# A change to a kernel

A Trainium2 kernel in raw Bass. Each change is traced through the code before it is run; then its result is given, and at the end why.

## The reference

~~~python
import numpy as np
import jax
import jax.numpy as jnp
def _softmax(x, axis=-1):
    return jax.nn.softmax(x, axis=axis)
def _gelu(x):
    return jax.nn.gelu(x, approximate=True)
def _silu(x):
    return jax.nn.silu(x)
def _sigmoid(x):
    return jax.nn.sigmoid(x)
def _layernorm(x, axis=-1, eps=1e-05):
    m = jnp.mean(x, axis=axis, keepdims=True)
    v = jnp.var(x, axis=axis, keepdims=True)
    return (x - m) / jnp.sqrt(v + eps)
def _scatter_add(tgt, idx, src, axis=0):
    return tgt.at[idx].add(src)
def _segment_sum(src, seg, n):
    return jax.ops.segment_sum(src, seg, n)
kernel_name = 'mk_prb_d1_jaxref_r8_5bf8eb'
def setup_inputs(seed: int=0):
    np.random.seed(seed)
    _w = jnp.asarray
    def _L0_attn_setup():
        import jax, jax.numpy as jnp
        import numpy as np
        import math
        HIDDEN = 256
        NUM_HEADS = 16
        HEAD_SIZE = HIDDEN // NUM_HEADS
        BATCH = 2
        SEQ = 256
        key = jax.random.key(seed)
        k_x, k_wq, k_bq, k_wo, k_bo = jax.random.split(key, 5)
        scale_in = 1.0 / math.sqrt(HIDDEN)
        return {'x': jax.random.normal(k_x, (BATCH, SEQ, HIDDEN), dtype=jnp.float32), 'Wqkv': jax.random.normal(k_wq, (HIDDEN, 3 * HIDDEN), dtype=jnp.float32) * scale_in, 'bqkv': jax.random.normal(k_bq, (3 * HIDDEN,), dtype=jnp.float32) * 0.01, 'Wo': jax.random.normal(k_wo, (HIDDEN, HIDDEN), dtype=jnp.float32) * scale_in, 'bo': jax.random.normal(k_bo, (HIDDEN,), dtype=jnp.float32) * 0.01}
    _L0_attn_in = _L0_attn_setup()
    def _L0_ffn_setup():
        import jax, jax.numpy as jnp
        import numpy as np
        _FP8_DTYPE = jnp.float8_e4m3fn
        _FP8_MAX = 448.0
        key = jax.random.key(seed)
        k_x, k_w = jax.random.split(key)
        B, S, IN, OUT = (2, 1024, 256, 256)
        x = jax.random.normal(k_x, (B, S, IN), dtype=jnp.float32)
        w_f32 = jax.random.normal(k_w, (OUT, IN), dtype=jnp.float32) * 0.02
        weight = w_f32.astype(_FP8_DTYPE)
        weight_scale = jnp.asarray(1.5, dtype=jnp.float32)
        input_scale = jnp.asarray(0.75, dtype=jnp.bfloat16)
        return {'x': x, 'weight': weight, 'weight_scale': weight_scale, 'input_scale': input_scale}
    _L0_ffn_in = _L0_ffn_setup()
    _d = {'L0_attn_x': _L0_attn_in['x'], 'L0_attn_Wqkv': _L0_attn_in['Wqkv'], 'L0_attn_bqkv': _L0_attn_in['bqkv'], 'L0_attn_Wo': _L0_attn_in['Wo'], 'L0_attn_bo': _L0_attn_in['bo'], 'L0_ffn_weight': _L0_ffn_in['weight'], 'L0_ffn_weight_scale': _L0_ffn_in['weight_scale'], 'L0_ffn_input_scale': _L0_ffn_in['input_scale']}
    _x0 = _d['L0_attn_x']
    _d['L0_attn_x'] = jax.random.normal(jax.random.fold_in(jax.random.key(seed), 1), (8, 256, 256), dtype=_x0.dtype)
    del _x0
    return _d
def reference(L0_attn_x, L0_attn_Wqkv, L0_attn_bqkv, L0_attn_Wo, L0_attn_bo, L0_ffn_weight, L0_ffn_weight_scale, L0_ffn_input_scale):
    def _L0_attn_ref(x, Wqkv, bqkv, Wo, bo):
        import jax, jax.numpy as jnp
        import numpy as np
        import math
        HIDDEN = 256
        NUM_HEADS = 16
        HEAD_SIZE = HIDDEN // NUM_HEADS
        BATCH = 2
        SEQ = 256
        b, s, _ = x.shape
        kqv = x @ Wqkv + bqkv
        kqv = kqv.reshape(b, s, 3, NUM_HEADS, HEAD_SIZE)
        q = kqv[:, :, 0]
        k = kqv[:, :, 1]
        v = kqv[:, :, 2]
        scores = jnp.einsum('bsnh,btnh->bnst', k, q) / math.sqrt(HEAD_SIZE)
        ones = jnp.ones_like(scores)
        scores = jnp.triu(scores) + -10000.0 * jnp.tril(ones, k=-1)
        attn = jax.nn.softmax(scores, axis=2)
        out = jnp.einsum('bnkq,bknh->bqnh', attn, v)
        out = out.reshape(b, s, NUM_HEADS * HEAD_SIZE)
        return out @ Wo + bo
    def _L0_ffn_ref(x, weight, weight_scale, input_scale):
        import jax, jax.numpy as jnp
        import numpy as np
        _FP8_DTYPE = jnp.float8_e4m3fn
        _FP8_MAX = 448.0
        orig_dtype = x.dtype
        w = weight.astype(orig_dtype) * weight_scale.astype(orig_dtype)
        s_f32 = input_scale.astype(jnp.float32)
        x_scaled = x.astype(jnp.float32) / s_f32
        x_fp8 = jnp.clip(x_scaled, -_FP8_MAX, _FP8_MAX).astype(_FP8_DTYPE)
        x_qdq = x_fp8.astype(orig_dtype) * s_f32.astype(orig_dtype)
        return jnp.einsum('bsi,oi->bso', x_qdq, w)
    x = L0_attn_x
    xn = _layernorm(x, axis=-1)
    x = x + _L0_attn_ref(xn, L0_attn_Wqkv, L0_attn_bqkv, L0_attn_Wo, L0_attn_bo) + _L0_ffn_ref(xn, L0_ffn_weight, L0_ffn_weight_scale, L0_ffn_input_scale)
    return x
_drawn_inputs = setup_inputs
def setup_inputs(seed=0):
    import zlib
    import numpy as np
    out = dict(_drawn_inputs(seed))
    spreads = {}
    factors = {'L0_attn_bqkv': 5.51, 'L0_attn_bo': 6.672}
    for name, (base, spread) in spreads.items():
        noise = np.random.default_rng([zlib.crc32(name.encode()), seed]).standard_normal(out[name].shape)
        drawn = base * np.exp(spread * noise) if base else spread * noise
        out[name] = jnp.asarray(drawn.astype(out[name].dtype))
    for name, factor in factors.items():
        out[name] = (out[name] * factor).astype(out[name].dtype)
    return out
~~~

## The kernel

This version passes the check below. Parts that the changes do not touch are left out, as marked.

~~~python
from contextlib import ExitStack
import concourse.bass as bass
from concourse import mybir
ALU = mybir.AluOpType
ACT = mybir.ActivationFunctionType
AX_X = mybir.AxisListType.X
BF16 = mybir.dt.bfloat16
FP16 = mybir.dt.float16
F32 = mybir.dt.float32
I32 = mybir.dt.int32
U8 = mybir.dt.uint8
U16 = mybir.dt.uint16
P = 128
B = 8
S = 256
D = 256
H = 16
HD = D // H
TB = S // P
KT = D // P
HALF = H // 2
SLOTS = 6
EPS = 1e-5
SCALE = HD ** -0.5
MASKED = -10000.0 / SCALE
FP8_MAX = 448.0
PARTS = 3
Q_BLOCKS = (0, 0, 1, 2)
K_BLOCKS = (2, 1, 0, 0)
RUN = 3 * HD
PROD = 2 * RUN
Q_READ = 112
ROW_MAX = PROD
ROW_MASK = PROD + PARTS
MB = 5
MASK_ROWS = -(-P // MB)
K_SOFT = PROD + PARTS
K_MAX = ROW_MASK + MASK_ROWS
G = 2.0 ** 24
MASK_C = 16.0
NVC = HD + 1
USES = {
# ... lines 43 to 45 left out
EARLY = B - 2
USES_BEFORE = {"A": [("k", 0), ("k", 1)], "B": [("xT", 0), ("q", 0), ("xT", 1), ("q", 1), ("v", 0)]}
FIRST, LAST = -1, B + 1
LOOP = range(2, 6)
class Step:
    def __init__(self, n, like):
        self.n, self.like, self.par = n, like, like % 2
    def has(self, off):
        return 0 <= self.like + off < B
    def uses(self, bank):
        uses = [(who, off) for who, off in USES[bank]
                if self.has(off) and (who, self.like + off) not in USES_BEFORE[bank]]
        if bank == "A" and self.like == EARLY:
            uses.insert(uses.index(("proj", -1)), ("max_early", 1))
        if bank == "A" and self.like == EARLY + 1:
            uses.remove(("max_h1", 0))
        return uses
    def does(self, name):
        return name in [who for bank in "AB" for who, _ in self.uses(bank)]
    def use_before(self, bank, name):
        uses = self.uses(bank)
        at = [who for who, _ in uses].index(name)
        if at:
            return uses[at - 1][0], self.n + uses[at - 1][1]
        for back in range(1, self.like - FIRST + 1):
            uses = Step(self.n, self.like - back).uses(bank)
            if uses:
                return uses[-1][0], self.n - back + uses[-1][1]
        return USES_BEFORE[bank][-1]
def all_steps(eng, run):
    for n in range(FIRST, LOOP.start):
        run(Step(n, n))
    with eng.Fori(0, len(LOOP) // 2) as turn:
        n = turn * 2 + LOOP.start
        run(Step(n, LOOP.start))
        run(Step(n + 1, LOOP.start + 1))
    for n in range(LOOP.stop, LAST + 1):
        run(Step(n, n))
def wait(eng, sem, value, passed=None):
    if not isinstance(value, int) or value > 0:
        eng.wait_ge(sem, value)
        if not isinstance(value, int) and passed is not None:
            eng.sem_inc(passed, 1)
def build(nc, x, wqkv, bqkv, wo, bo, w8, w8_scale, in_scale, out):
    ctx = ExitStack()
    with ctx:
        def sb(name, shape, dt=F32):
            return ctx.enter_context(nc.sbuf_tensor(name, shape, dt))
        def psum(name, shape, dt=F32):
            return ctx.enter_context(nc.psum_tensor(name, shape, dt))
        def sem(name):
            return ctx.enter_context(nc.semaphore(name))
        ident = sb("ident", [P, P])
        ident_bf = sb("ident_bf", [P, P], BF16)
# ... lines 100 to 106 left out
        wo_sb = sb("wo_sb", [P, KT, D])
# ... lines 108 to 126 left out
        NT = B * TB
# ... lines 128 to 145 left out
        parts = {qk: sb(f"{qk}_parts", [P, 2, PARTS, KT, S], BF16) for qk in "qk"}
        rest = {qk: sb(f"{qk}_rest", [P, KT, S]) for qk in "qk"}
        q_stack = sb("q_stack", [P, 2, H, S], BF16)
        k_stack = sb("k_stack", [P, 2, H, S], BF16)
        v_sb = sb("v_sb", [P, 2, TB, H, 32])
# ... lines 151 to 153 left out
        neg_parts = sb("neg_parts", [P, 2, TB, PARTS, HALF], BF16)
        e_arg = sb("e_arg", [P, 2, TB, HALF])
        e_sb = sb("e_sb", [P, 2, 2, TB, HALF])
        max_rows = sb("max_rows", [PARTS * HALF, 2, S], BF16)
# ... lines 158 to 163 left out
        oT = sb("oT", [P, KT, S])
        xb = sb("xb", [P, TB, D])
        y1 = sb("y1", [P, 2, TB, D])
        y = sb("y", [P, 2, TB, D])
        q_rows = HD * len(Q_BLOCKS) + Q_READ - PROD
        scratch = {qk: nc.dram_tensor(f"{qk}_scratch", (2, 2, rows, HALF, S), BF16, kind="Internal").ap()
                   for qk, rows in (("q", q_rows), ("k", HD * len(K_BLOCKS)))}
        ps1 = psum("ps1", [P, 1024])
        ps2 = psum("ps2", [P, 1024])
        pso = psum("pso", [P, 2, 2, S])
        bank = {"A": psum("bankA", [P, 512]), "B": psum("bankB", [P, 512])}
        AT = {"q": (0, 1, 2), "k": (2, 1, 0)}
# ... lines 176 to 178 left out
        passed = sem("passed")
# ... lines 180 to 185 left out
        v_ones_ready = sem("v_ones_ready")
# ... lines 187 to 192 left out
        part1_ready, rest_ready = sem("part1_ready"), sem("rest_ready")
        part2_ready, split_ready = sem("part2_ready"), sem("split_ready")
        spilled = [sem(f"{qk}_spilled") for qk in "qk"]
# ... lines 196 to 198 left out
        neg_step, max_mm, max_rows_ready = sem("neg_step"), sem("max_mm"), sem("max_rows_ready")
# ... lines 200 to 204 left out
        oT_mm, oT_ready = sem("oT_mm"), sem("oT_ready")
        quant_dve, quant_pool = sem("quant_dve"), sem("quant_pool")
        ffn_mm, xb_ready, y1_ready = sem("ffn_mm"), sem("xb_ready"), sem("y1_ready")
        proj_mm, y_ready = sem("proj_mm"), sem("y_ready")
        out_landed = [sem(f"out_landed{p}") for p in range(2)]
        read = {"xT": (xT_ready, 1, 1), "q": (rest_ready, 2, 1), "k": (rest_ready, 2, 2),
                "v": (v_ready, 1, 1), "max_h0": (max_rows_ready, 2, 1), "max_h1": (max_rows_ready, 2, 2),
                "max_early": (max_rows_ready, 2, 2),
                "suffix0": (masked_ready, 2, 1), "suffix1": (masked_ready, 2, 2),
                "o0": (norm_step, 6, 1), "o1": (norm_step, 6, 4),
                "norm_o0": (oT_ready, 2, 1), "norm_o1": (oT_ready, 2, 2),
                "ffn": (y1_ready, 1, 1), "proj": (y_ready, 1, 1)}
        STACK_DMAS = 4
        SPILL_DMAS = 4
        MASK_DMAS = 8
        CONSTS = 3
        X_GROUPS = ((0, TB), (TB, 2 * TB), (2 * TB, B * TB))
        x_tok = x.rearrange("b (t p) d -> p (b t) d", p=P)
        block = ctx.enter_context(nc.Block())
        @block.sync
        def _(sp):
            for par in range(2):
                sp.sem_inc(out_landed[par], 16)
            def load_x(g):
                lo, hi = X_GROUPS[g]
                sp.dma_start(x_all[:, lo:hi, :], x_tok[:, lo:hi, :]).then_inc(x_landed[g], 16)
# ... lines 231 to 235 left out
            for t, src in ((in_scale_bf[:], in_scale.partition_broadcast(P)),
                           (w8_scale_f[:], w8_scale.partition_broadcast(P)),
                           (w8_raw[:], w8.bitcast(U8).rearrange("(k p) n -> p k n", p=P))):
                sp.dma_start(t, src).then_inc(ffn_landed, 16)
            sp.dma_start(wqkv_sb[:, :, 2 * D:], w_in[:, :, 2 * D:]).then_inc(wv_landed, 16)
            sp.dma_start(bv_all[:], bqkv[2 * D:3 * D].partition_broadcast(P)).then_inc(wv_landed, 16)
            load_x(2)
            sp.dma_start(bo_all[:], bo.partition_broadcast(P)).then_inc(proj_landed, 16)
            sp.dma_start(wo_sb[:], wo.rearrange("(k p) n -> p k n", p=P)).then_inc(proj_landed, 16)
            again = Q_READ - ROW_MAX
            sp.wait_ge(const_ready, CONSTS)
# ... lines 247 to 268 left out
            def stack(b, par, half):
                wait(sp, ph2_mm, SLOTS * (b - 2) + 3 * half + 3, passed)
                heads = slice(HALF * half, HALF * half + HALF)
                for j, (stack_sb, qk, runs) in enumerate(((q_stack, "q", ((0, 0, RUN), (RUN, HD, Q_READ - RUN))),
                                                          (k_stack, "k", ((0, HD, RUN), (RUN, 0, RUN))))):
                    wait(sp, spilled[j], 16 * SPILL_DMAS * (b + 1), passed)
                    for to, at, rows in runs:
                        sp.dma_start(stack_sb[to:to + rows, par, heads, :],
                                     scratch[qk][par, half, at:at + rows]).then_inc(stack_landed[half], 16)
            def max_to_stack(b, par, half):
                wait(sp, max_rows_ready, 2 * b + half + 1, passed)
                sp.dma_start(q_stack[ROW_MAX:ROW_MASK, par, HALF * half:HALF * half + HALF, :],
                             max_rows[:, half, :]).then_inc(max_landed[half], 16)
# ... lines 282 to 310 left out
        def _(pool):
            steps = [0]
            def link(ins):
                steps[0] += 1
                ins.then_inc(pool_chain, 1)
                pool.wait_ge(pool_chain, steps[0])
# ... lines 317 to 321 left out
            link(pool.affine_select(out=ident[:], in_=ident[:], compare_op=ALU.not_equal, fill=1.0,
                                    base=0, pattern=[[-1, P]], channel_multiplier=1))
            pool.tensor_copy(ident_bf[:], ident[:]).then_inc(const_ready, 1)
            link(pool.memset(fixed_k[0:PARTS], 1.0))
            link(pool.affine_select(out=fixed_q[:], in_=fixed_q[:], compare_op=ALU.is_ge, fill=G,
# ... lines 327 to 339 left out
            pool.affine_select(out=neg_floor[:, TB - 1], in_=neg_floor[:, TB - 1], compare_op=ALU.not_equal,
                               fill=3.0e38, base=-(P - 1), pattern=[[0, HALF]],
                               channel_multiplier=1).then_inc(floor_ready, 1)
            pool.wait_ge(floor_ready, 1)
            def causal(b, i):
                c = SLOTS * b + i
                wait(pool, exp_done, c + 1, passed)
                pr = probs[:, i % 2, :]
                if i % 3 < 2:
                    v, heads = pr.rearrange("p (h t) -> p h t", h=4)[:, :, 0:P], 4
                else:
                    v, heads = pr.rearrange("p (h t) -> p h t", h=HALF), HALF
                pool.affine_select(out=v, in_=v, compare_op=ALU.is_ge, fill=0.0, base=0,
                                   pattern=[[0, heads], [1, P]], channel_multiplier=-1).then_inc(causal_done, 1)
            def split(b, par, qk):
                j = "qk".index(qk)
                pt, r = parts[qk], rest[qk]
                wait(pool, rest_ready, 2 * b + j + 1, passed)
                pool.tensor_scalar(pt[:, par, AT[qk][1]], r[:], 1.0, 1.0, ALU.mult, ALU.mult).then_inc(part2_ready, 1)
                wait(pool, part2_ready, 2 * b + j + 1, passed)
                pool.tensor_tensor(pt[:, par, AT[qk][2]], r[:], pt[:, par, AT[qk][1]], ALU.subtract).then_inc(split_ready, 1)
            def round_x(b, par):
                wait(pool, quant_dve, 4 * b + 4, passed)
                pool.tensor_tensor(x_sum[:], x_clip[:, par], x_big[:, par], ALU.add).then_inc(quant_pool, 1)
                wait(pool, quant_pool, 2 * b + 1, passed)
                wait(pool, ffn_mm, b - 1, passed)
                pool.tensor_tensor(xq[:, par], x_sum[:], x_big[:, par], ALU.subtract).then_inc(quant_pool, 1)
            def residual(b):
                wait(pool, y1_ready, b, passed)
                pool.tensor_tensor(xb[:], x_all[:, bass.ds(TB * b, TB), :],
                                   out_bias[:].unsqueeze(1).to_broadcast([P, TB, D]),
                                   ALU.add).then_inc(xb_ready, 1)
            def run(st):
# ... lines 373 to 377 left out
                        round_x(0, 0)
                    causal(n, 2)
                if st.does("xT"):
                    split(n + 2, p, "q")
                if st.does("xT"):
                    split(n + 2, p, "k")
                if st.has(0):
                    causal(n, 3)
                if st.has(1) and st.like > FIRST:
# ... lines 387 to 390 left out
                    residual(n + 1)
                if st.has(0):
                    causal(n, 5)
            for b in range(2):
                split(b, b, "q")
                split(b, b, "k")
            pool.wait_ge(out_bias_ready, 1)
            for g in range(3):
                pool.wait_ge(x_landed[g], 16)
# ... lines 400 to 402 left out
        def _(act):
            def square_roots(g):
                lo, hi = X_GROUPS[g]
                act.wait_ge(init_dve, 2 * g + 1)
                act.activation(std[:, lo:hi], var_eps[:, lo:hi], ACT.Sqrt).then_inc(std_ready, 1)
            def exponentials(st, b, i):
                c = SLOTS * b + i
                act.wait_ge(ph2_mm, c + 1)
                wait(act, pv_mm, c - 1)
                ps = ps1 if st.like == B - 1 and i % 2 else ps2
                act.activation(probs[:, i % 2, :], ps[:], ACT.Exp, scale=SCALE).then_inc(exp_done, 1)
            def part1(b, par, qk, bk):
                j = "qk".index(qk)
                act.wait_ge((q_mm, k_mm)[j], b + 1)
                wait(act, spilled[j], 16 * SPILL_DMAS * (b - 1))
                for half in range(2):
                    ins = act.activation(parts[qk][:, par, AT[qk][0], half, :], bank[bk][:, half * S:half * S + S],
                                         ACT.Identity, bias=bqk_col[:, KT * j + half:KT * j + half + 1])
                ins.then_inc(part1_ready, 1)
            def values_out(b, par):
                act.wait_ge(v_mm, b + 1)
                wait(act, pv_mm, SLOTS * (b - 1))
                wait(act, suffix_mm, 2 * b - 2)
                act.activation(v_sb[:, par, :, :, 0:HD], bank["B"][:].rearrange("p (t h d) -> p t h d", t=TB, h=H),
                               ACT.Copy).then_inc(v_ready, 1)
            def o_out(b, half):
                c = 2 * b + half
                act.wait_ge(pv_mm, SLOTS * b + 3 * half + 3)
                wait(act, o_mm, c - 1)
                act.activation(o_raw[:, half], pso[:, half], ACT.Copy).then_inc(o_raw_ready, 1)
            def oT_out(b, half, bk):
                c = 2 * b + half
                act.wait_ge(oT_mm, c + 1)
                wait(act, proj_mm, b)
                act.activation(oT[:, half], bank[bk][:, 0:S], ACT.Copy).then_inc(oT_ready, 1)
            def max_out(b, par, half, bk):
                c = 2 * b + half
                act.wait_ge(neg_step, SLOTS * c + 6)
                wait(act, masked_ready, c - 3)
                act.activation(e_sb[:, par, half], e_arg[:, half], ACT.Exp, scale=SCALE).then_inc(e_ready, 1)
                act.wait_ge(max_mm, c + 1)
                wait(act, max_landed[half], 16 * b)
                act.activation(max_rows[:, half, :], bank[bk].ap().bitcast(BF16)[0:PARTS * HALF, 0:S],
                               ACT.Copy).then_inc(max_rows_ready, 1)
            def xT_out(b, par):
                act.wait_ge(xT_mm, b + 1)
                wait(act, v_mm, b - 1)
                wait(act, quant_dve, 4 * (b - 2) + 1)
                act.activation(xT[:, par], bank["B"][:].rearrange("p (k s) -> p k s", k=KT), ACT.Copy).then_inc(xT_ready, 1)
            def run(st):
                n, p = st.n, st.par
# ... lines 454 to 481 left out
                if st.has(0):
                    exponentials(st, n, 5)
                if st.like == EARLY:
                    max_out(n + 1, 1 - p, 1, "A")
            square_roots(0)
            act.wait_ge(w_landed, 16)
            for k in range(KT):
                ins = act.activation(wqk_sb[:, k].rearrange("p (m d h) -> p m d h", m=2 * KT, d=HD),
                                     wqkv_sb[:, k, 0:2 * D].rearrange("p (m h d) -> p m d h", m=2 * KT, d=HD), ACT.Copy)
            ins.then_inc(w_ordered, 1)
            square_roots(1)
            for b in range(2):
                xT_out(b, b)
                if b == 0:
                    act.wait_ge(bqk_col_ready, 1)
                part1(b, b, "q", "B")
                part1(b, b, "k", "A")
            act.wait_ge(v_ones_ready, 1)
            values_out(0, 0)
            square_roots(2)
            all_steps(act, run)
        @block.vector
        def _(dve):
            steps = [0]
            def link(ins, s=dve_chain):
                steps[0] += 1
                ins.then_inc(s, 1)
                dve.wait_ge(s, steps[0])
            def moments(lo, hi):
                for t in range(lo, hi):
                    ins = dve.bn_stats(stats[:, t, :], x_all[:, t, :])
                return ins
# ... lines 514 to 526 left out
            def normalise(b, par):
                wait(dve, xT_mm, b - 1)
                for t in range(TB):
                    i = TB * b + t
                    ins = dve.tensor_scalar(xn[:, par, t, :], x_all[:, bass.ds(i, 1), :].rearrange("p t d -> p (t d)"),
                                            mean_var[:, bass.ds(i, 1), 0], rstd[:, bass.ds(i, 1)],
                                            ALU.subtract, ALU.mult)
                ins.then_inc(xn_ready, 1)
            def scales():
                dve.wait_ge(ffn_landed, 3 * 16)
                link(dve.tensor_copy(in_scale_f[:], in_scale_bf[:]))
                dve.tensor_tensor(ffn_scale[:], in_scale_f[:], w8_scale_f[:], ALU.mult)
                link(dve.reciprocal(inv_in_scale[:], in_scale_f[:]))
            def fp8_weight():
                link(dve.tensor_copy(w8_wide[:], w8_raw[:]))
                dve.tensor_scalar(w8_mag[:], w8_wide[:], 0x7F, 7, ALU.bitwise_and, ALU.logical_shift_left)
                link(dve.tensor_scalar(w8_sign[:], w8_wide[:], 0x80, 8, ALU.bitwise_and, ALU.logical_shift_left))
                link(dve.tensor_tensor(w8_bits[:], w8_mag[:], w8_sign[:], ALU.bitwise_or))
                dve.tensor_scalar(w8_bf[:], w8_bits[:].bitcast(FP16), 256.0, None, ALU.mult).then_inc(w8_ready, 1)
            def clip_x(b, par):
                dve.wait_ge(xT_ready, b + 1)
                dve.tensor_scalar(x_over[:], xT[:, par], inv_in_scale[:, 0:1], FP8_MAX,
                                  ALU.mult, ALU.min).then_inc(quant_dve, 1)
                dve.wait_ge(quant_dve, 4 * b + 1)
                wait(dve, quant_pool, 2 * (b - 1))
                dve.tensor_scalar(x_clip[:, par], x_over[:], -FP8_MAX, None, ALU.max).then_inc(quant_dve, 1)
                dve.wait_ge(quant_dve, 4 * b + 2)
                dve.tensor_scalar(x_exp[:].bitcast(I32), x_clip[:, par].bitcast(I32), 0x7F800000, None,
                                  ALU.bitwise_and).then_inc(quant_dve, 1)
                dve.wait_ge(quant_dve, 4 * b + 3)
                dve.tensor_scalar(x_big[:, par], x_exp[:], 2.0 ** -6, 1.5 * 2.0 ** 20, ALU.max, ALU.mult).then_inc(quant_dve, 1)
            def maxima(st, b, i):
                half, j = i // 3, i % 3
                dve.wait_ge(ph1_mm, SLOTS * b + i + 1)
                ps = ps2 if st.like == FIRST and i % 2 else ps1
                if j == 0:
                    src, dst = ps[:].rearrange("p (h s) -> p h s", h=HALF), row_max[:, half, 0, :]
                else:
                    src, dst = ps[:].rearrange("p (h s) -> p h s", h=4), row_max[:, half, 1, 4 * j - 4:4 * j]
                dve.tensor_reduce(dst, src, AX_X, ALU.max).then_inc(max_done, 1)
# ... lines 567 to 585 left out
            def rest1(b, par, qk, bk):
                j = "qk".index(qk)
                dve.wait_ge(part1_ready, 2 * b + j + 1)
                wait(dve, split_ready, 2 * (b - 1) + j + 1)
                for half in range(2):
                    ins = dve.scalar_tensor_tensor(out=rest[qk][:, half, :], in0=bank[bk][:, half * S:half * S + S],
                                                   scalar=bqk_col[:, KT * j + half:KT * j + half + 1],
                                                   in1=parts[qk][:, par, AT[qk][0], half, :], op0=ALU.add, op1=ALU.subtract)
                ins.then_inc(rest_ready, 1)
            def masked_part(b, par, half, bk):
                c = 2 * b + half
                dve.wait_ge(suffix_mm, c + 1)
                dve.wait_ge(e_ready, c + 1)
                wait(dve, norm_step, 3 * (c - 2) + 1)
                dve.tensor_tensor(o_masked[:, half], bank[bk][:, 0:H * NVC].rearrange("p (h d) -> p h d", h=H),
                                  e_sb[:, par, half].rearrange("p t h -> p (t h)").unsqueeze(2).to_broadcast([P, H, NVC]),
                                  ALU.mult).then_inc(masked_ready, 1)
            def sum_o(b, half, bk):
                c = 2 * b + half
                dve.wait_ge(o_mm, c + 1)
                dve.wait_ge(masked_ready, c + 1)
                dve.tensor_tensor(o_sum[:, half], bank[bk][:].rearrange("p (h d) -> p h d", h=H)[:, :, 0:NVC],
                                  o_masked[:, half], ALU.add).then_inc(norm_step, 1)
            def divide_o(b, half):
                c = 2 * b + half
                dve.wait_ge(norm_step, 3 * c + 1)
                dve.reciprocal(o_den[:, half, :], o_sum[:, half, :, HD]).then_inc(norm_step, 1)
                dve.wait_ge(norm_step, 3 * c + 2)
                wait(dve, oT_mm, c - 1)
                dve.tensor_tensor(o_tok[:, half].rearrange("p t (h d) -> p (t h) d", d=HD), o_sum[:, half, :, 0:HD],
                                  o_den[:, half].unsqueeze(2).to_broadcast([P, H, HD]),
                                  ALU.mult).then_inc(norm_step, 1)
            def run(st):
                n, p = st.n, st.par
                if st.does("xT") and st.like > 0:
                    normalise(n + 2, p)
                if st.has(-2):
                    b = n - 2
                    dve.wait_ge(proj_mm, b + 1)
                    wait(dve, out_landed[p], 8 * (b - p) + 16)
                    dve.tensor_tensor(y[:, p], bank["A"][:].rearrange("p (t d) -> p t d", t=TB), y1[:, p],
                                      ALU.add).then_inc(y_ready, 1)
                if st.has(1):
                    maxima(st, n + 1, 0)
# ... lines 630 to 656 left out
                    dve.scalar_tensor_tensor(out=y1[:, p], in0=bank["A"][:].rearrange("p (t d) -> p t d", t=TB),
                                             scalar=ffn_scale[:, 0:1], in1=xb[:], op0=ALU.mult, op1=ALU.add).then_inc(y1_ready, 1)
# ... lines 659 to 680 left out
            dve.wait_ge(bqk_mm, 1)
            dve.tensor_copy(bqk_col[:], ps1[:, 0:2 * KT]).then_inc(bqk_col_ready, 1)
            scales()
            dve.memset(v_sb[:, 0], 1.0)
            dve.memset(v_sb[:, 1], 1.0).then_inc(v_ones_ready, 1)
            dve.wait_ge(bqk_col_ready, 1)
            dve.wait_ge(v_ones_ready, 1)
            at, last = X_GROUPS[2]
            rest1(0, 0, "q", "B")
            dve.wait_ge(x_landed[2], 16)
            moments(at, at + 3)
            rest1(0, 0, "k", "A")
            moments(at + 3, at + 10)
            rest1(1, 1, "q", "B")
            link(moments(at + 10, last))
            rest1(1, 1, "k", "A")
            fp8_weight()
            dve.wait_ge(bias_mm, 1)
            dve.tensor_copy(bv_T[:], pso[:, 0, 0].rearrange("p (k m) -> p k m", k=KT)).then_inc(bv_T_ready, 1)
            statistics(2)
            dve.wait_ge(w8_mm, 1)
            dve.tensor_copy(w8T[:], ps2[:].bitcast(BF16)[:, 0:KT * D].rearrange("p (k o) -> p k o", k=KT)).then_inc(w8T_ready, 1)
            dve.wait_ge(bias_mm, 2)
            dve.wait_ge(proj_landed, 2 * 16)
            dve.tensor_tensor(out_bias[:], pso[:, 1, 0], bo_all[:], ALU.add).then_inc(out_bias_ready, 1)
            dve.wait_ge(floor_ready, 1)
            all_steps(dve, run)
        @block.tensor
        def _(pe):
            def take(st, bk, name):
                if st is None:
                    before = taken[bk][-1] if taken[bk] else None
                    taken[bk].append((name, sum(who == name for who, _ in taken[bk])))
                else:
                    before = st.use_before(bk, name)
                if before:
                    who, b = before
                    s, per_batch, count = read[who]
                    pe.wait_ge(s, per_batch * b + count)
                return bank[bk]
            taken = {"A": [], "B": []}
            def phase1(st, b, par, i):
# ... lines 723 to 736 left out
                else:
                    for h in range(4):
# ... lines 739 to 741 left out
                        mm = pe.matmul(ps[:, h * S + P:h * S + S], q_stack[0:K_MAX, par, hh, P:S],
                                       k_stack[0:K_MAX, par, hh, P:S], start=True, stop=True)
                mm.then_inc(ph1_mm, 1)
            def phase2(st, b, par, i):
                half, j = i // 3, i % 3
                if st.like == B - 1:
                    ps = (ps2, ps1)[i % 2]
                    pe.wait_ge(max_done, SLOTS * B)
                    pe.wait_ge(exp_done, SLOTS * b + max(i - 1, 0))
                else:
                    ps = ps2
                    wait(pe, exp_done, SLOTS * b + i)
                if j == 0:
                    pe.wait_ge(max_landed[half], 16 * (b + 1))
                if j < 2:
                    for h in range(4):
                        hh = HALF * half + 4 * j + h
                        mm = pe.matmul(ps[:, h * S:h * S + S], k_stack[0:K_SOFT, par, hh, 0:P],
                                       q_stack[0:K_SOFT, par, hh, :], start=True, stop=True)
                else:
                    for h in range(HALF):
                        hh = HALF * half + h
                        mm = pe.matmul(ps[:, h * P:h * P + P], k_stack[0:K_SOFT, par, hh, P:S],
                                       q_stack[0:K_SOFT, par, hh, P:S], start=True, stop=True)
                mm.then_inc(ph2_mm, 1)
            def values(st, b, par, i):
                half, j = i // 3, i % 3
                pe.wait_ge(causal_done, SLOTS * b + i + 1)
                if j == 0:
                    wait(pe, o_raw_ready, 2 * (b - 1) + half + 1)
                    if half == 0:
                        pe.wait_ge(v_ready, b + 1)
                    if st.like == 0:
                        pe.wait_ge(out_bias_ready, 1)
                pr = probs[:, i % 2, :]
                if j < 2:
                    for q in range(4):
                        mm = pe.matmul(pso[32 * q:32 * q + 32, half, j, :], v_sb[:, par, 0, HALF * half + 4 * j + q, :],
                                       pr[:, q * S:q * S + S], start=(j == 0), stop=False, skip_group_check=True)
                else:
                    for g in range(2):
                        for q in range(4):
                            h = 4 * g + q
                            mm = pe.matmul(pso[32 * q:32 * q + 32, half, g, P:S], v_sb[:, par, 1, HALF * half + h, :],
                                           pr[:, h * P:h * P + P], start=False, stop=True, skip_group_check=True)
                mm.then_inc(pv_mm, 1)
            def transpose_x(st, b, par):
                pe.wait_ge(xn_ready, b + 1)
                dst = take(st, "B", "xT")
                for k in range(KT):
                    for t in range(TB):
                        mm = pe.transpose(dst[:, k * S + t * P:k * S + t * P + P], xn[:, par, t, k * P:k * P + P], ident[:])
                mm.then_inc(xT_mm, 1)
            def project_qk(st, b, par, qk, bk):
                j = "qk".index(qk)
                pe.wait_ge(xT_ready, b + 1)
                dst = take(st, bk, qk)
                for m in range(KT):
                    for k in range(KT):
                        col = j * D + m * P
                        mm = pe.matmul(dst[:, m * S:m * S + S], wqk_sb[:, k, col:col + P], xT[:, par, k, :],
                                       start=(k == 0), stop=(k == KT - 1))
                mm.then_inc((q_mm, k_mm)[j], 1)
            def tokens_by(dst, lhsT, rhs):
                for t in range(TB):
                    for k in range(KT):
                        mm = pe.matmul(dst[:, t * D:t * D + D], lhsT[:, k, t * P:t * P + P], rhs[:, k, :],
                                       start=(k == 0), stop=(k == KT - 1))
                return mm
            def project_v(st, b, par):
                pe.wait_ge(xT_ready, b + 1)
                tokens_by(take(st, "B", "v"), xT[:, par], wqkv_sb[:, :, 2 * D:]).then_inc(v_mm, 1)
            def transpose_max(st, b, half, bk, use=None):
                pe.wait_ge(neg_step, 6 * (2 * b + half) + 6)
                dst = take(st, bk, use or f"max_h{half}").ap().bitcast(BF16)
                for t in range(TB):
                    mm = pe.transpose(dst[0:PARTS * HALF, t * P:t * P + P],
                                      neg_parts[:, half, t].rearrange("p r h -> p (r h)"), ident_bf[:])
                mm.then_inc(max_mm, 1)
            def suffix(st, b, par, half):
                pe.wait_ge(v_ready, b + 1)
                dst = take(st, "B", f"suffix{half}")
                heads = slice(HALF * half, HALF * half + HALF)
                w = HALF * NVC
                pe.matmul(dst[:, 0:w], later[:], v_sb[:, par, 0, heads, 0:NVC], start=True, stop=False)
                pe.matmul(dst[:, 0:w], ones[:], v_sb[:, par, 1, heads, 0:NVC], start=False, stop=True)
                pe.matmul(dst[:, w:2 * w], later[:], v_sb[:, par, 1, heads, 0:NVC], start=True, stop=True).then_inc(suffix_mm, 1)
            def transpose_o(st, b, half, bk):
                pe.wait_ge(o_raw_ready, 2 * b + half + 1)
                dst = take(st, bk, f"o{half}")
                for t in range(TB):
                    for g in range(2):
                        at = (2 * t + g) * P
                        mm = pe.transpose(dst[:, at:at + P], o_raw[:, half, g, t * P:t * P + P], ident[:])
                mm.then_inc(o_mm, 1)
            def transpose_norm_o(st, b, half):
                pe.wait_ge(norm_step, 3 * (2 * b + half) + 3)
                dst = take(st, "A", f"norm_o{half}")
                for t in range(TB):
                    mm = pe.transpose(dst[:, t * P:t * P + P], o_tok[:, half, t, :], ident[:])
                mm.then_inc(oT_mm, 1)
            pe.wait_ge(const_ready, 1)
            transpose_x(None, 0, 0)
            pe.wait_ge(bqk_ready, 1)
            pe.transpose(ps1[:, 0:2 * KT], bqk_ordered[:], ident[0:2 * KT, 0:2 * KT]).then_inc(bqk_mm, 1)
            pe.wait_ge(w_ordered, 1)
            for b in range(2):
# ... lines 849 to 851 left out
                project_qk(None, b, b, "k", "A")
            pe.wait_ge(wv_landed, 2 * 16)
            project_v(None, 0, 0)
            for k in range(KT):
                mm = pe.transpose(pso[:, 0, 0, k * P:k * P + P], bv_all[:, k * P:k * P + P], ident[:])
            mm.then_inc(bias_mm, 1)
            pe.wait_ge(bv_T_ready, 1)
            pe.wait_ge(proj_landed, 2 * 16)
            for k in range(KT):
                mm = pe.matmul(pso[:, 1, 0], bv_T[:, k], wo_sb[:, k], start=(k == 0), stop=(k == KT - 1))
            mm.then_inc(bias_mm, 1)
            pe.wait_ge(w8_ready, 1)
            for k in range(KT):
                for o in range(KT):
                    mm = pe.transpose(ps2[:].bitcast(BF16)[:, k * D + o * P:k * D + o * P + P], w8_bf[:, o, k * P:k * P + P], ident_bf[:])
            mm.then_inc(w8_mm, 1)
            pe.wait_ge(mask_landed, MASK_DMAS * 16)
            pe.wait_ge(w8T_ready, 1)
            pe.wait_ge(const_ready, CONSTS)
            def run(st):
                n, p = st.n, st.par
                for i in range(SLOTS):
# ... lines 874 to 881 left out
                            phase2(st, n, p, j)
                    if i > 0 and st.has(0):
                        values(st, n, p, i - 1)
                    if i == 0 and st.has(-1):
                        values(st, n - 1, 1 - p, SLOTS - 1)
                    if i == 0:
                        if st.has(-1):
                            transpose_norm_o(st, n - 1, 0)
                        if st.does("xT"):
                            transpose_x(st, n + 2, p)
                    elif i == 1:
                        if st.does("max_h1"):
# ... lines 894 to 896 left out
                    elif i == 2:
                        if st.does("xT"):
                            project_qk(st, n + 2, p, "k", "A")
                        if st.has(-1):
                            suffix(st, n - 1, 1 - p, 1)
                    elif i == 3:
                        if st.has(-1):
# ... lines 904 to 906 left out
                        if st.has(0):
                            pe.wait_ge(quant_pool, 2 * n + 2)
                            tokens_by(take(st, "A", "ffn"), xq[:, p], w8T[:]).then_inc(ffn_mm, 1)
                    elif i == 4:
                        if st.has(0):
# ... lines 912 to 914 left out
                    else:
                        if st.has(0):
                            transpose_o(st, n, 0, "B")
                        if st.has(-1):
                            if st.like == EARLY:
                                transpose_max(st, n + 1, 1, "A", "max_early")
                            pe.wait_ge(oT_ready, 2 * n)
                            tokens_by(take(st, "A", "proj"), oT[:], wo_sb[:]).then_inc(proj_mm, 1)
            all_steps(pe, run)
_INS = ["L0_attn_x", "L0_attn_Wqkv", "L0_attn_bqkv", "L0_attn_Wo", "L0_attn_bo", "L0_ffn_weight",
        "L0_ffn_weight_scale", "L0_ffn_input_scale"]
def kernel(**inputs):
# ... lines 927 to 932 left out
    for name in _INS:
        a = _np.ascontiguousarray(inputs[name])
        arrays[f"in_{name}_dram"] = a
        args.append(nc.dram_tensor(f"in_{name}_dram", a.shape, _mybir.dt.from_np(a.dtype), kind="ExternalInput").ap())
    args.append(nc.dram_tensor("out_0_dram", (B, S, D), _mybir.dt.float32, kind="ExternalOutput").ap())
# ... lines 938 to 941 left out
~~~

## The check

Each version is built for the chip and then run in the instruction-level simulator with its race detector on. The run must end, and the outputs must be finite and agree with the reference within bounds. A version can fail by a data race, a semaphore race, a deadlock, NaN or inf, wrong values, a read of memory that it has not written, or a refusal by the build. The simulator fills memory that was never written with NaN and refuses most reads of bytes that still belong to an earlier tile.

## Change 1, to the kernel above

~~~diff
--- before.py
+++ after.py
@@ -55,8 +55,6 @@
     def uses(self, bank):
         uses = [(who, off) for who, off in USES[bank]
                 if self.has(off) and (who, self.like + off) not in USES_BEFORE[bank]]
-        if bank == "A" and self.like == EARLY:
-            uses.insert(uses.index(("proj", -1)), ("max_early", 1))
         if bank == "A" and self.like == EARLY + 1:
             uses.remove(("max_h1", 0))
         return uses
@@ -209,16 +207,23 @@
         out_landed = [sem(f"out_landed{p}") for p in range(2)]
         read = {"xT": (xT_ready, 1, 1), "q": (rest_ready, 2, 1), "k": (rest_ready, 2, 2),
                 "v": (v_ready, 1, 1), "max_h0": (max_rows_ready, 2, 1), "max_h1": (max_rows_ready, 2, 2),
-                "max_early": (max_rows_ready, 2, 2),
                 "suffix0": (masked_ready, 2, 1), "suffix1": (masked_ready, 2, 2),
                 "o0": (norm_step, 6, 1), "o1": (norm_step, 6, 4),
                 "norm_o0": (oT_ready, 2, 1), "norm_o1": (oT_ready, 2, 2),
                 "ffn": (y1_ready, 1, 1), "proj": (y_ready, 1, 1)}
         STACK_DMAS = 4
         SPILL_DMAS = 4
+        WARM_UP = 36
         MASK_DMAS = 8
         CONSTS = 3
         X_GROUPS = ((0, TB), (TB, 2 * TB), (2 * TB, B * TB))
+        def split(eng, b, par, qk):
+            j = "qk".index(qk)
+            pt, r = parts[qk], rest[qk]
+            wait(eng, rest_ready, 2 * b + j + 1, passed)
+            eng.tensor_scalar(pt[:, par, AT[qk][1]], r[:], 1.0, 1.0, ALU.mult, ALU.mult).then_inc(part2_ready, 1)
+            wait(eng, part2_ready, 2 * b + j + 1, passed)
+            eng.tensor_tensor(pt[:, par, AT[qk][2]], r[:], pt[:, par, AT[qk][1]], ALU.subtract).then_inc(split_ready, 1)
         x_tok = x.rearrange("b (t p) d -> p (b t) d", p=P)
         block = ctx.enter_context(nc.Block())
         @block.sync
@@ -351,13 +356,6 @@
                     v, heads = pr.rearrange("p (h t) -> p h t", h=HALF), HALF
                 pool.affine_select(out=v, in_=v, compare_op=ALU.is_ge, fill=0.0, base=0,
                                    pattern=[[0, heads], [1, P]], channel_multiplier=-1).then_inc(causal_done, 1)
-            def split(b, par, qk):
-                j = "qk".index(qk)
-                pt, r = parts[qk], rest[qk]
-                wait(pool, rest_ready, 2 * b + j + 1, passed)
-                pool.tensor_scalar(pt[:, par, AT[qk][1]], r[:], 1.0, 1.0, ALU.mult, ALU.mult).then_inc(part2_ready, 1)
-                wait(pool, part2_ready, 2 * b + j + 1, passed)
-                pool.tensor_tensor(pt[:, par, AT[qk][2]], r[:], pt[:, par, AT[qk][1]], ALU.subtract).then_inc(split_ready, 1)
             def round_x(b, par):
                 wait(pool, quant_dve, 4 * b + 4, passed)
                 pool.tensor_tensor(x_sum[:], x_clip[:, par], x_big[:, par], ALU.add).then_inc(quant_pool, 1)
@@ -378,9 +376,9 @@
                         round_x(0, 0)
                     causal(n, 2)
                 if st.does("xT"):
-                    split(n + 2, p, "q")
+                    split(pool, n + 2, p, "q")
                 if st.does("xT"):
-                    split(n + 2, p, "k")
+                    split(pool, n + 2, p, "k")
                 if st.has(0):
                     causal(n, 3)
                 if st.has(1) and st.like > FIRST:
@@ -391,9 +389,6 @@
                     residual(n + 1)
                 if st.has(0):
                     causal(n, 5)
-            for b in range(2):
-                split(b, b, "q")
-                split(b, b, "k")
             pool.wait_ge(out_bias_ready, 1)
             for g in range(3):
                 pool.wait_ge(x_landed[g], 16)
@@ -442,7 +437,8 @@
                 act.activation(e_sb[:, par, half], e_arg[:, half], ACT.Exp, scale=SCALE).then_inc(e_ready, 1)
                 act.wait_ge(max_mm, c + 1)
                 wait(act, max_landed[half], 16 * b)
-                act.activation(max_rows[:, half, :], bank[bk].ap().bitcast(BF16)[0:PARTS * HALF, 0:S],
+                src = bank[bk].ap() if bk else ps1[:]
+                act.activation(max_rows[:, half, :], src.bitcast(BF16)[0:PARTS * HALF, 0:S],
                                ACT.Copy).then_inc(max_rows_ready, 1)
             def xT_out(b, par):
                 act.wait_ge(xT_mm, b + 1)
@@ -482,16 +478,17 @@
                 if st.has(0):
                     exponentials(st, n, 5)
                 if st.like == EARLY:
-                    max_out(n + 1, 1 - p, 1, "A")
+                    max_out(n + 1, 1 - p, 1, None)
             square_roots(0)
             act.wait_ge(w_landed, 16)
             for k in range(KT):
                 ins = act.activation(wqk_sb[:, k].rearrange("p (m d h) -> p m d h", m=2 * KT, d=HD),
                                      wqkv_sb[:, k, 0:2 * D].rearrange("p (m h d) -> p m d h", m=2 * KT, d=HD), ACT.Copy)
             ins.then_inc(w_ordered, 1)
-            square_roots(1)
             for b in range(2):
                 xT_out(b, b)
+                if b == 0:
+                    square_roots(1)
                 if b == 0:
                     act.wait_ge(bqk_col_ready, 1)
                 part1(b, b, "q", "B")
@@ -623,7 +620,8 @@
                     b = n - 2
                     dve.wait_ge(proj_mm, b + 1)
                     wait(dve, out_landed[p], 8 * (b - p) + 16)
-                    dve.tensor_tensor(y[:, p], bank["A"][:].rearrange("p (t d) -> p t d", t=TB), y1[:, p],
+                    src = pso[:, 0] if st.like == B + 1 else bank["A"][:].rearrange("p (t d) -> p t d", t=TB)
+                    dve.tensor_tensor(y[:, p], src, y1[:, p],
                                       ALU.add).then_inc(y_ready, 1)
                 if st.has(1):
                     maxima(st, n + 1, 0)
@@ -687,13 +685,17 @@
             dve.wait_ge(v_ones_ready, 1)
             at, last = X_GROUPS[2]
             rest1(0, 0, "q", "B")
+            split(dve, 0, 0, "q")
             dve.wait_ge(x_landed[2], 16)
             moments(at, at + 3)
             rest1(0, 0, "k", "A")
+            split(dve, 0, 0, "k")
             moments(at + 3, at + 10)
             rest1(1, 1, "q", "B")
+            split(dve, 1, 1, "q")
             link(moments(at + 10, last))
             rest1(1, 1, "k", "A")
+            split(dve, 1, 1, "k")
             fp8_weight()
             dve.wait_ge(bias_mm, 1)
             dve.tensor_copy(bv_T[:], pso[:, 0, 0].rearrange("p (k m) -> p k m", k=KT)).then_inc(bv_T_ready, 1)
@@ -747,6 +749,8 @@
                 if st.like == B - 1:
                     ps = (ps2, ps1)[i % 2]
                     pe.wait_ge(max_done, SLOTS * B)
+                    if i == 1:
+                        pe.wait_ge(max_rows_ready, 2 * B)
                     pe.wait_ge(exp_done, SLOTS * b + max(i - 1, 0))
                 else:
                     ps = ps2
@@ -811,9 +815,9 @@
             def project_v(st, b, par):
                 pe.wait_ge(xT_ready, b + 1)
                 tokens_by(take(st, "B", "v"), xT[:, par], wqkv_sb[:, :, 2 * D:]).then_inc(v_mm, 1)
-            def transpose_max(st, b, half, bk, use=None):
+            def transpose_max(st, b, half, bk):
                 pe.wait_ge(neg_step, 6 * (2 * b + half) + 6)
-                dst = take(st, bk, use or f"max_h{half}").ap().bitcast(BF16)
+                dst = take(st, bk, f"max_h{half}").ap().bitcast(BF16)
                 for t in range(TB):
                     mm = pe.transpose(dst[0:PARTS * HALF, t * P:t * P + P],
                                       neg_parts[:, half, t].rearrange("p r h -> p (r h)"), ident_bf[:])
@@ -841,6 +845,8 @@
                     mm = pe.transpose(dst[:, t * P:t * P + P], o_tok[:, half, t, :], ident[:])
                 mm.then_inc(oT_mm, 1)
             pe.wait_ge(const_ready, 1)
+            for _ in range(WARM_UP):
+                pe.transpose(ps1[:, 0:P], ident[:], ident[:])
             transpose_x(None, 0, 0)
             pe.wait_ge(bqk_ready, 1)
             pe.transpose(ps1[:, 0:2 * KT], bqk_ordered[:], ident[0:2 * KT, 0:2 * KT]).then_inc(bqk_mm, 1)
@@ -852,6 +858,26 @@
                 project_qk(None, b, b, "k", "A")
             pe.wait_ge(wv_landed, 2 * 16)
             project_v(None, 0, 0)
+            def project_o(st, b, k):
+                pe.wait_ge(oT_ready, 2 * b + k + 1)
+                if st.like == B:
+                    dst = pso[:, 0].rearrange("p g t -> p (g t)")
+                elif k == 0:
+                    dst = take(st, "A", "proj")
+                else:
+                    dst = bank["A"]
+                for t in range(TB):
+                    mm = pe.matmul(dst[:, t * D:t * D + D], oT[:, k, t * P:t * P + P], wo_sb[:, k],
+                                   start=(k == 0), stop=(k == KT - 1), skip_group_check=True)
+                if k == KT - 1:
+                    mm.then_inc(proj_mm, 1)
+            def transpose_max_early(b):
+                pe.wait_ge(neg_step, 6 * (2 * b + 1) + 6)
+                dst = ps1[:].bitcast(BF16)
+                for t in range(TB):
+                    mm = pe.transpose(dst[0:PARTS * HALF, t * P:t * P + P],
+                                      neg_parts[:, 1, t].rearrange("p r h -> p (r h)"), ident_bf[:])
+                mm.then_inc(max_mm, 1)
             for k in range(KT):
                 mm = pe.transpose(pso[:, 0, 0, k * P:k * P + P], bv_all[:, k * P:k * P + P], ident[:])
             mm.then_inc(bias_mm, 1)
@@ -882,11 +908,15 @@
                             phase2(st, n, p, j)
                     if i > 0 and st.has(0):
                         values(st, n, p, i - 1)
+                    if st.like == B and i == 0:
+                        suffix(st, n - 1, 1 - p, 1)
                     if i == 0 and st.has(-1):
                         values(st, n - 1, 1 - p, SLOTS - 1)
                     if i == 0:
                         if st.has(-1):
                             transpose_norm_o(st, n - 1, 0)
+                        if st.like == B:
+                            project_o(st, n - 1, 0)
                         if st.does("xT"):
                             transpose_x(st, n + 2, p)
                     elif i == 1:
@@ -897,7 +927,7 @@
                     elif i == 2:
                         if st.does("xT"):
                             project_qk(st, n + 2, p, "k", "A")
-                        if st.has(-1):
+                        if st.has(-1) and st.like < B:
                             suffix(st, n - 1, 1 - p, 1)
                     elif i == 3:
                         if st.has(-1):
@@ -916,10 +946,11 @@
                         if st.has(0):
                             transpose_o(st, n, 0, "B")
                         if st.has(-1):
+                            if st.like < B:
+                                project_o(st, n - 1, 0)
                             if st.like == EARLY:
-                                transpose_max(st, n + 1, 1, "A", "max_early")
-                            pe.wait_ge(oT_ready, 2 * n)
-                            tokens_by(take(st, "A", "proj"), oT[:], wo_sb[:]).then_inc(proj_mm, 1)
+                                transpose_max_early(n + 1)
+                            project_o(st, n - 1, 1)
             all_steps(pe, run)
 _INS = ["L0_attn_x", "L0_attn_Wqkv", "L0_attn_bqkv", "L0_attn_Wo", "L0_attn_bo", "L0_ffn_weight",
         "L0_ffn_weight_scale", "L0_ffn_input_scale"]
~~~

### Trace

1. The diff, in order.
   - `uses`, `read` and `transpose_max` lose `max_early`, so it leaves bank A's chain.
   - `split` moves out of the Pool block and takes an engine. It touches `rest`, `parts`, `rest_ready`, `part2_ready` and `split_ready`.
   - Pool's start-up splits for batches 0 and 1 move to DVE.
   - `max_out` reads `ps1` when `bk` is None.
   - `square_roots(1)` moves behind `xT_out(0, 0)`.
   - The y add at `like == B + 1` reads `pso[:, 0]`.
   - `phase2` gains a wait on `max_rows_ready` at i == 1.
   - 36 warm-up transposes write `ps1[:, 0:P]`.
   - `project_o` replaces `tokens_by` for the projection, one k per call.
   - `transpose_max_early` writes `ps1`.
   - At `like == B`, `suffix` and `project_o(…, 0)` run at i == 0.

2. Start-up splits. Could DVE read `rest` too early, or reuse it too early? `rest1(0, 0, "q")` raises `rest_ready` to 1 and `split` waits for 1. The rounding raises `part2_ready` to 1, waited for before the subtract, which raises `split_ready` to 1. The counts continue 2, 3, 4. `rest1(1, 1, "q")` waits `split_ready` >= 1 and the k one waits for 2, both already issued ahead on the same queue, so neither can block for ever. The operands are [P, KT, S] SBUF tensors, legal on VectorE.

3. Two engines now increment `part2_ready` and `split_ready`. Can Pool's increment meet a wait meant for DVE's? Pool's first split is batch 2 and waits `rest_ready` >= 5. That increment comes from a DVE `rest1` queued after all four DVE splits. The Trainium skill's PSUM page states that VectorE's queue is strict FIFO, so Pool's fifth increment follows DVE's fourth. The waiting lines of `spill` are left out. The printed counts keep their order.

4. `square_roots(1)`. ACT now first waits `xT_mm` >= 1 in `xT_out`. That comes from `transpose_x(None, 0, 0)`, which needs `xn_ready` 1 from the first `normalise`. Whether DVE waits for the second root before that `normalise` lies in `statistics` and the left-out start-up lines. No printed line shows a cycle.

5. Warm-up. `ident` is final before the `ident_bf` copy that raises `const_ready`, and PE waits for 1. The output is fp32 [P, 128] in `ps1`. The next PE write to `ps1` is the `bqk_ordered` transpose, and DVE reads columns 0:4 only after its `bqk_mm`. Matmuls complete in program order, so the read sees the later data.

6. Early maxima in `ps1`. At step 6, i == 5, PE waits `neg_step` >= 6 * 15 + 6 = 96. The maxima of batch 7, half 1, come before that count through `maxima`, which read `ps1`; part of the negation lines is left out. The transposes fill 16-bit columns 0:256 on 24 partitions. ACT waits `max_mm` >= 16 and reads exactly those. The next writer of `ps1` is `phase2` for batch 7 at i == 1, behind `max_rows_ready` >= 16, and that sixteenth increment is this `max_out`. Slots 3 and 5 follow on PE. Ordered on both sides, and ACT's `max_out` needs nothing from step 7's slot 1.

7. Step 8, `like == B`. `suffix(7, half 1)` takes bank B as `suffix1`. Its predecessor resolves from `uses`, not from the call's place. `USES` is left out, but `transpose_o(7, 0)` at step 7, i == 5, is the last printed bank B use before it. `sum_o(7, 0)` does not need `values(7, 5)`, so issuing `suffix` ahead makes no visible cycle.

8. Does `project_o(7, 0)` overwrite `pso[:, 0]` before `o_out(7, 0)` has read it? It waits `oT_ready` >= 15. That needs `transpose_norm_o(7, 0)`, which needs `norm_step` from `sum_o`, which needs `o_mm`, which needs `o_raw_ready` 15, the copy out of `pso[:, 0]`. The remaining reader, `o_out(7, 1)`, uses `pso[:, 1]`, another 2 KiB bank. DVE reads `pso[:, 0]` after `proj_mm` >= 8, and the flattened columns `t*D` land at index g = t, matching `y1[:, p]`. Closed.

9. `oT` reuse. `oT_out(b)` waits `proj_mm` >= b. The increment sits on the last k = 1 matmul, after the k = 0 matmuls in PE order. No early overwrite.

10. Does the accumulation across two calls survive? The old `tokens_by` had t outside and k inside: t = 0 with k = 0, 1, then t = 1. The new order, for example for batch 0 at step 1, i == 5, is:
    - `project_o(st, 0, 0)`: t = 0 to columns 0:256, `start=True`; t = 1 to columns 256:512, `start=True`.
    - `project_o(st, 0, 1)`: t = 0, `start=False`; t = 1, `start=False`.

    `bankA` is [P, 512] fp32 = 2048 bytes, one bank, and every matmul has M = 128, all four quadrants. Both groups are therefore open at once in the same bank and quadrants.

11. The Trainium skill's PSUM page states that a first matmul with the start flag clears the written-bits of the whole 2 KiB bank over the quadrants it writes. It also states that a later matmul without the flag overwrites where the bit is clear.
    - After k = 0, t = 0, bits 0:256 are set.
    - After k = 0, t = 1, bits 0:256 are cleared and 256:512 are set.
    - k = 1, t = 0 finds clear bits and overwrites, so the k = 0 product of columns 0:256 is lost.
    - k = 1, t = 1 finds set bits and adds correctly.

    Does the kernel itself need the bank-wide clear? In `values`, j = 1 writes `pso[…, half, 1, :]` with `start=False` each batch. Only the clear made by j = 0 in the same bank makes that an overwrite and not a sum over batches. `skip_group_check=True` on the new matmuls asks that the builder's group check not be applied.

12. Extent. Batches 0 to 6 in bank A, at steps 1 to 7, lose it. At step 8, `pso[:, 0]` is 2 * 256 * 4 = 2048 bytes, again one bank, and the two calls have the same order. Between them at `like == B` nothing printed restores the t = 0 bits. So for every batch, tokens 0:128 receive only the hidden columns 128:256 (heads 8 to 15) of `out @ Wo`. The missing half is an ordinary-sized projection term, finite, and not rounding noise.

13. Weighing. The overwrite in step 10 is certain on every schedule, since PE issues both starts before either k = 1 matmul. The cross-engine `split_ready` counts and the moved `square_roots(1)` are the only other exposures, and printed order or FIFO covers what can be seen of them. The accesses are ordered and the run should end, so the forecast is a finite output that disagrees in the first 128 tokens of each batch.

Verdict before the run: it gives wrong values (chance of passing: 4 in 100).

### Result

The version gave wrong values.

~~~text
output 0 (8, 256, 256): relative error 1.214e-01 (under 2e-2 is asked for); farthest at (2, 0, 87): 0.9667635560035706 for -1.321333408355713
~~~

## Trying a fix

Steps 10 to 12 found it: the farthest element, (2, 0, 87), is token 0 of batch 2, inside the predicted tokens 0:128, and 1.214e-01 fits a lost half projection. `project_o` must clear its bank only once, at k = 0, t = 0; other printed groups do not interleave starts within one bank and quadrant.

~~~diff
--- before.py
+++ after.py
@@ -869,5 +869,5 @@
                 for t in range(TB):
                     mm = pe.matmul(dst[:, t * D:t * D + D], oT[:, k, t * P:t * P + P], wo_sb[:, k],
-                                   start=(k == 0), stop=(k == KT - 1), skip_group_check=True)
+                                   start=(k == 0 and t == 0), stop=(k == KT - 1), skip_group_check=True)
                 if k == KT - 1:
                     mm.then_inc(proj_mm, 1)
~~~

The first matmul clears the bits of all 512 columns in four quadrants. The t = 1 matmul of k = 0 then finds clear bits and overwrites, and both k = 1 matmuls add. The same holds in `pso[:, 0]` at step 8. `values` already relies on such an overwrite at j = 1. No count or wait changes. The remaining risk is a second value fault hidden beneath the first, in the early maxima or the left-out lines, which seems small. Chance of passing: 95 in 100.

The patched version passed the check.

The run passed, so the outputs agree and no race or hang is reported; it does not show the chip's behaviour, as the patched version was not run on a chip. The patch cures the fault: one start per bank now opens both token groups. It adds no wait and gives up no overlap; the split into two `project_o` calls and the rest of the change stay. The printed code shows no other place to mend.

## Why change 1 failed

The deciding rule comes from the Trainium skill's PSUM page: on trn2 a start matmul clears the written-bits of its whole 2 KiB bank over the quadrants it writes, and a matmul without start overwrites where the bit is clear.

The old `tokens_by` was protected by running `k` inside `t`, so the first half had finished before the second start. A trn2 chip would lose the term silently too, by that page's measurements; not run.

The trace in hindsight. The forecast was right, for the real cause: steps 10 and 11 decided it, and step 12 gave the extent. These numbers hold when recounted: `neg_step` 6 * 15 + 6 = 96; `oT_ready` 2 * 7 + 0 + 1 = 15; `max_mm` 16; `proj_mm` 8 for batch 7; 24 partitions for the early maxima.

Steps 3, 4 and 7 rested partly on left-out lines (`spill`, `statistics`, `USES`). The patched version leaves those orders as they were and passes, so no race or hang arises from them for this build in the simulator. Step 13 named the two engines incrementing `split_ready` as an exposure, not as a fault, and the patched version still has both. Its words "the only other exposures" go too far, since step 7 also leans on the left-out `USES`.

To carry over. When a change swaps the loop order or splits a matmul accumulation into several calls, list the start flags per PSUM bank and quadrant in issue order, and check that none falls between another group's first and last matmul there.
